# A change to a kernel

A Trainium2 kernel in raw Bass. Each change is traced through the code before it is run; then its result is given, and at the end why.

## The inputs

From the reference program:

~~~python
kernel_name = 'mk_gnn_preln_d2_gnn_r8_1e8d78'
~~~

The reference program's inputs, by name, type and shape:

~~~text
x: float32 [3750, 256]
src: int32 [120000]
dst: int32 [120000]
edge_type_8: int32 [120000]
L0_gnn_conv_weights: float32 [8, 4, 256, 64]
L0_gnn_attn_l: float32 [8, 4, 64]
L0_gnn_attn_r: float32 [8, 4, 64]
L0_gnn_h_bias: float32 [256]
L1_gnn_basis: float32 [4, 256, 256]
L1_gnn_comp: float32 [8, 4]
L1_gnn_loop_w: float32 [256, 256]
L1_gnn_h_bias: float32 [256]
L1_gnn_ln_gamma: float32 [256]
L1_gnn_ln_beta: float32 [256]
~~~

## The kernel

This version passes the check below. Parts that the changes do not touch are left out, as marked.

~~~python
from contextlib import ExitStack
import concourse.bass as bass
import numpy as np
from concourse import mybir
N, E, D, NREL, NH, HD = 3750, 120000, 256, 8, 4, 64
NB = 30
TAIL = N - (NB - 1) * 128
PAIRS = (E + NB * 255) // 256
CH = 2 * PAIRS
G = 32
KT = -(-CH // 128)
PAD = KT * 128 - CH
GROUPS = [(PAD, G - PAD)] + [(k, G) for k in range(G, KT * 128, G)]
SLOTS = E // 128 + NB
TWOS = (SLOTS - NB) // 2 * 2
GROUPS1 = [(k, min(G, SLOTS - k)) for k in range(0, SLOTS, G)]
UNITS = [(k, 2) for k in range(0, TWOS, 2)] + [(k, 1) for k in range(TWOS, SLOTS)]
ENT = 2 * NB + 1
BY_SP = [56 * j + 55 for j in range(17)]
BY_ACT = []
ER, EC = 125, 960
PARTS = (slice(0, 112), slice(112, ER))
EP = E + 128
ROW0 = D + NH
WIDE = NREL * (ROW0 + NH)
CW = 424
FAR = 1048576.0
NEG = -1e30
CUT = 1e31
BIG = float(2.0**100)
F32, I32, BF16, FR = mybir.dt.float32, mybir.dt.int32, mybir.dt.bfloat16, mybir.dt.float32r
UPPER = -4096
ND = 5
CUTS = 15
SIGNS = 21
TURN = 22
ALU = mybir.AluOpType
ACT = mybir.ActivationFunctionType
AX = mybir.AxisListType.X
VE, SE, SYE = mybir.EngineType.DVE, mybir.EngineType.Activation, mybir.EngineType.SP
def program(nc, x, src, dst, et, w0, al, ar, hb0, basis, comp, loopw, hb1, gam, bet, out):
    tab0 = nc.dram_tensor("tab0", [NB * 128 * NREL, ROW0], F32).ap()
    tab1 = nc.dram_tensor("tab1", [NB * 128 * NREL, D], F32).ap()
    w1d = [nc.dram_tensor(f"w1d{i}", [128, 2, 2304], F32).ap() for i in range(2)]
    sdst = nc.dram_tensor("sdst", [EP, 1], F32).ap()
    skey = nc.dram_tensor("skey", [EP, 1], F32).ap()
    okey = nc.dram_tensor("okey", [E], F32).ap()
    place = nc.dram_tensor("place", [N, 1], F32).ap()
    dlt = nc.dram_tensor("dlt", [KT * 128, 128], BF16).ap()
    typ = nc.dram_tensor("typ", [KT * 128, 128], BF16).ap()
    qd = nc.dram_tensor("qd", [KT * 128, 127], F32).ap()
    maskd = nc.dram_tensor("maskd", [6, KT, 4, 4, G], F32).ap()
    rtot = nc.dram_tensor("rtot", [ER], F32).ap()
    ctx = ExitStack()
    with ctx:
        def sb(name, shape, dt=F32):
            return ctx.enter_context(nc.sbuf_tensor(name, shape, dt))
        def sem(name):
            return ctx.enter_context(nc.semaphore(name))
        def over(name, shape, dt, at):
            return nc.alloc_sbuf_tensor_at(name, shape, dt, offset=at)[tuple(slice(None) for _ in shape)]
        X = sb("X", [128, NB, D])
        acc_at = nc.sbuf_base
        ACC = sb("ACC", [128, NB * ROW0])
        z_at = nc.sbuf_base
        Z = sb("Z", [128, 2 * G * ROW0])
        FE = Z[:, :].rearrange("p (s k f) -> p s k f", s=2, f=ROW0)
        STF = Z[:, 0:2 * NREL * ROW0].rearrange("p (s n) -> p s n", s=2)
        ST = [Z[:, a:a + 2 * NREL * ROW0].rearrange("p (s r f) -> p s r f", s=2, f=ROW0) for a in (0, G * ROW0)]
        z0 = 2 * NREL * ROW0
        W0 = Z[:, z0:z0 + 4096].rearrange("p (c n) -> p c n", c=2)
        BAS = Z[:, z0 + 4096:z0 + 6144].rearrange("p (c b o) -> p c b o", c=2, b=4)
        PRD = Z[:, z0 + 6144:z0 + 8192]
        oh_at = nc.sbuf_base
        OHZ = sb("OHZ", [128, 2 * G * 128])
        OH = OHZ[:, :].rearrange("p (s k d) -> p s k d", s=2, d=128)
        ERB = ACC[:, 6656:6656 + NB * 32]
        DLB = OHZ[:, G * 128:].bitcast(BF16).rearrange("p (s k e) -> p s k e", s=2, e=128)
        ALR = (OHZ[:, 4800:6848], Z[:, z0 + 4096:z0 + 6144])
        DN, SN, TN, KN, JN = (OHZ[0:ER, EC * i:EC * (i + 1)] for i in range(5))
        TK = OHZ[:, 4800:5824].rearrange("p (t e) -> p t e", e=128)
        TL = OHZ[:, 5824:6848].rearrange("p (t e) -> p t e", e=128)
        H = OHZ[:, 6848:7360].rearrange("p (s f) -> p s f", s=2)
        H1 = OHZ[:, 6144:6912].rearrange("p (s f) -> p s f", s=3)
        MR = OHZ[0:48, 7360:7872].rearrange("p (g h k) -> p g h k", g=4, h=4)
        er3_at = nc.sbuf_base
        ER3 = sb("ER3", [128, 3, NB * 32], BF16)
        idb = sb("idb", [128, 128], BF16)
        dl_at = nc.sbuf_base
        DL = sb("DL", [128, KT * 128], BF16)
        KI = sb("KI", [128, KT * 128], I32)
        td_at = nc.sbuf_base
        TD = sb("TD", [128, KT, 128])
        TY = TD[:, :, :].rearrange("p t e -> p (t e)").bitcast(BF16).rearrange("p (s c) -> p s c", s=2)
        iob = sb("iob", [128, 128])
        IDX = sb("IDX", [128, 130])
        before, ident, after = IDX[:, 0:128], IDX[:, 1:129], IDX[:, 2:130]
        ones = sb("ones", [128, 128])
        rows = sb("rows", [128, 4, D])
        cmp_ = sb("cmp", [128, 32])
        wel = sb("wel", [128, 2, 64])
        weh = sb("weh", [128, 2, 64], FR)
        wex = sb("wex", [128, 2, 64], FR)
        WH = (over("wh0", [128, 2, WIDE], FR, acc_at), over("wh1", [128, 2, 2048], FR, z_at + 4 * 4160))
        WX = (over("wx0", [128, 2, WIDE], FR, z_at + 4 * z0 + 32768), over("wx1", [128, 2, 2048], FR, z_at))
        WL = (over("wlh", [128, 2, 256], FR, td_at), over("wlx", [128, 2, 256], FR, td_at + 2048))
        HX = (over("hx0", [128, 2, 2, 256], FR, acc_at + 8 * WIDE), over("hx1", [128, 2, 2, 256], FR, z_at + 4 * 12480))
        HXA = over("hxa", [128, 2, ND, 256], FR, dl_at)
        ELB = sb("ELB", [128, ND, 32])
        MT = ACC[:, 5632:7680]
        st6 = sb("st6", [128, NB, 6])
        mv = sb("mv", [128, NB, 2])
        ve = sb("ve", [128, NB])
        sd = sb("sd", [128, NB])
        rs = sb("rs", [128, NB])
        nmr = sb("nmr", [128, NB])
        dn4 = sb("dn4", [128, 2, 4])
        rc4 = sb("rc4", [128, 2, 4])
        H0 = sb("H0", [128, 2, D])
        HM = (H0, OHZ[:, 5632:6144].rearrange("p (s f) -> p s f", s=2))
        sm = sb("sm", [128, 2, NB])
        io30 = sb("io30", [128, NB])
        kid = sb("kid", [128, KT])
        cnp = sb("cnp", [128, 32])
        stt = sb("stt", [128, NB + 1])
        nbf = sb("nbf", [128, NB])
        nbi = sb("nbi", [128, NB], I32)
        nch = sb("nch", [128, NB])
        inc = sb("inc", [128, NB])
        zer = sb("zer", [128, NB])
        bse = sb("bse", [128, NB])
        t830 = sb("t830", [128, KT, NB])
        bk = sb("bk", [128, KT])
        lo = sb("lo", [128, KT])
        off = sb("off", [128, KT])
        offi = sb("offi", [128, KT], I32)
        bkc = sb("bkc", [128, KT])
        bkt = sb("bkt", [KT, 128])
        b260 = sb("b260", [KT, 64], I32)
        b32 = sb("b32", [KT, 64], I32)
        erm_at = nc.sbuf_base
        ERM = sb("ERM", [128, 1024])
        HXL = over("hxl", [128, 2, 256], FR, erm_at + 2048)
        TLB = ERM[:, 0:512].bitcast(BF16).rearrange("p (t e) -> p t e", e=128)
        TYB = ERM[:, 512:1024].bitcast(BF16).rearrange("p (t e) -> p t e", e=128)
        LW = [ERM[:, 512 * i:512 * i + 512].rearrange("p (c o) -> p c o", c=2) for i in range(2)]
        erg_at = nc.sbuf_base
        ERG = sb("ERG", [128, G // 2, 96], BF16)
        TI = OHZ[:, 1920:2944].bitcast(I32).rearrange("p (t e) -> p t e", e=128)
        E61 = ERG[:, :, :].rearrange("p q r -> p (q r)").bitcast(F32)
        t61 = E61[:, 0:KT * ENT].rearrange("p (t e) -> p t e", e=ENT)
        end61, base61, blk61 = (E61[:, KT * ENT + ENT * i:KT * ENT + ENT * i + ENT] for i in range(3))
        off1 = sb("off1", [128, KT])
        offi1 = sb("offi1", [128, KT], I32)
        lo1 = sb("lo1", [128, KT])
        unit_at = bkt[:, :].bitcast(I32)
        TDF = TD[:, :, :].rearrange("p t e -> p (t e)")
        pid = sb("pid", [128, 2], I32)
        own = sb("own", [128, 2])
        key16 = sb("key16", [128, 16])
        pick = sb("pick", [128, 16])
        EV = sb("EV", [128, G * 4])
        E2 = sb("E2", [128, G * 4])
        QQ = sb("QQ", [128, 129])
        FW = sb("FW", [128, 128])
        BW = sb("BW", [128, 128])
        MX = sb("MX", [128, 128])
        ZR = sb("ZR", [128, 128])
        EX = sb("EX", [128, 128])
        PK = sb("PK", [128, 2])
        RV = sb("RV", [1, 2, 128])
        mk_at = nc.sbuf_base
        MK = sb("MK", [1, 6, 128])
        ROWKEY = over("rowkey", [128, KT * 128], I32, er3_at)
        QROWS = [over(f"qs{i}", [128, D], F32, erg_at + 1024 * i) for i in range(3)] + \
                [over(f"qa{i}", [128, D], F32, mk_at + 1024 * i) for i in range(3)]
        MA = sb("MA", [128, 6, KT])
        MB = sb("MB", [128, 4, KT])
        MC = sb("MC", [128, 2, KT])
        sf = sb("sf", [1, 128])
        tb = sb("tb", [1, 128])
        CF = sb("CF", [1, 2, 128])
        CC = sb("CC", [128, 2])
        g4 = sb("g4", [1, 8, 4])
        sp4 = sb("sp4", [1, 4])
        F4 = sb("F4", [128, 4])
        nxi = sb("nxi", [ER, 1], I32)
        nxt = sb("nxt", [ER, 1])
        vio = sb("vio", [1, 1])
        flag = sb("flag", [1, 1], I32)
        qi = ERM[0:ER, 0:256].bitcast(I32).rearrange("p (a q) -> p a q", a=2)
        qf_ = ERM[0:ER, 256:768].rearrange("p (a q) -> p a q", a=4)
        qc = sb("qc", [ER, 8])
        qn = sb("qn", [ER, 2], I32)
        qs = FW[0:ER, 0:60].rearrange("p (a n) -> p a n", a=2)
        PB = [ctx.enter_context(nc.psum_tensor(f"PB{i}", [128, 512], F32)) for i in range(8)]
        q_c, q_a = [sem(f"q_c{i}") for i in range(2)], [sem(f"q_a{i}") for i in range(2)]
        q_l, q_g, q_s, q_p = ([sem(f"q_{n}{i}") for i in range(2)] for n in "lgsp")
        q_0, q_1 = sem("q_0"), sem("q_1")
        def sort_if_needed(e):
            di, dr = qi[:, 1, 0:1], qi[:, 0, 0:ER]
            drf, eq, tree, lower = (qf_[:, i, :] for i in range(4))
            dcf, tot, rank, cnt, new, key, last, pos = (qc[:, i:i + 1] for i in range(8))
            def hold(s, to):
                e.wait_ge(s, to)
                e.sem_inc(q_1, 1)
            def chain(s, base):
                done = [0]
                def link(ins):
                    ins.then_inc(s, 1)
                    done[0] += 1
                    hold(s, base + done[0])
                return link, done
            def total(link, to):
                w = 64
                while w:
                    link(e.tensor_tensor(tree[:, 0:w], tree[:, 0:w], tree[:, w:2 * w], ALU.add))
                    w //= 2
                link(e.tensor_copy(to, tree[:, 0:1]))
            def piece(i, second):
# ... lines 221 to 291 left out
        s_m, s_w1p, s_er, s_dp, s_nx, s_mt, s_mr = (sem(f"s_{n}") for n in ("m", "w1p", "er", "dp", "nx", "mt", "mr"))
        s_tu, s_sc, s_ty, s_es, s_oh, s_pick, s_eg = (sem(f"s_{n}") for n in ("tu", "sc", "ty", "es", "oh", "pick", "eg"))
        s_e2, s_et, s_pk, s_row, s_rv, s_cf, s_cc = (sem(f"s_{n}") for n in ("e2", "et", "pk", "row", "rv", "cf", "cc"))
        s_z, s_fx, s_mx, s_zr, s_xr, s_wt, s_fm1, s_ff, s_ef = (
            sem(f"s_{n}") for n in ("z", "fx", "mx", "zr", "xr", "wt", "fm1", "ff", "ef"))
        s_sr, s_pair, s_add, s_acc, s_o1, s_ge, s_id, s_ap, s_pl = (
# ... lines 298 to 311 left out
        d_dlt, d_qd, d_mk = (sem(f"d_{n}") for n in ("dlt", "qd", "mk"))
        d_tab = [sem(f"d_tab{i}") for i in range(2)]
        d_gm, d_gq = sem("d_gm"), sem("d_gq")
        d_dlb = [sem(f"d_dlb{i}") for i in range(2)]
# ... lines 316 to 322 left out
        NG = len(GROUPS)
        full = (NB - 1) * 128
        XS = ((0, 2), (2, 6), (6, 14), (14, 22), (22, NB - 1))
        NORMS = [(0, 2), (2, 6)] + [(a, a + 3) for a in range(6, NB, 3)]
        NPAIR = CH // 2
        NUNIT = len(UNITS)
        FIN = 11
        def x_of(k):
            return next((i for i, (a, b) in enumerate(XS) if k < b), len(XS))
        def norm_of(b):
            return next(i for i, (a, c) in enumerate(NORMS) if b < c) + 1
        def hx_of(layer, b, i):
            return HXA[:, i, b, :] if layer == 0 and b < ND else HX[layer][:, i, b % 2, :]
        def product_no(layer, b, j):
            if layer == 0 and b < ND:
                return 4 * b + j + 1 if j < 4 else 4 * ND + b + 1
            return 5 * b + j + 1 if layer == 0 else 5 * NB + 4 * b + j + 1
        def last_product(layer, b):
            return product_no(layer, b, 4 if layer == 0 else 3)
        def h_of(layer, b):
            return H[:, b % 2, :] if layer == 0 else H1[:, b % 3, :]
        def reuses_hx(layer, b):
            return b > 1 and (layer == 1 or b >= ND + 2)
        def pair_no(g, q):
            return (GROUPS[g][0] - PAD) // 2 + q
        def units_before(k):
            return sum(a < k for a, n in UNITS)
        def units_of(g):
            k0, n = GROUPS1[g]
            return range(units_before(k0), units_before(k0 + n))
        def quarters(g):
            return -(-GROUPS[g][1] // 8)
        def batch_no(g, c):
            return sum(quarters(i) for i in range(g)) + c // 8
        def halves(g):
            return 2 if GROUPS[g][1] > 4 else 1
        def scored(g, half):
            return sum(halves(i) for i in range(g)) + half + 1
        def all_scored(g):
            return scored(g, halves(g) - 1)
        def mask_loads(g):
            return 1 if GROUPS[g][1] == G else 4
        def added_in_turn(g):
            return 0 if GROUPS[g][1] <= 8 else 9 if g == NG - 1 else 4
        def cuts(g):
            return (6, 10, 14) if g == NG - 1 else (5, 8, 11)
        def landed(layer, g, k):
            if layer == 0:
                return d_fe[g % 2][0], sum(16 * GROUPS[i][1] for i in range(g % 2, g + 1, 2))
            before = sum(16 * GROUPS[i][1] for i in range(g % 2, NG, 2)) if k == 0 else 0
            return d_fe[g % 2][k], before + sum(16 * (part(i, c) == k) for i in range(g % 2, g + 1, 2) for c in range(GROUPS1[i][1])
                                               if not direct(GROUPS1[i][0] + c))
        def part(g, c):
            return c // 4 if g == len(GROUPS1) - 1 else c // 8
        def direct(k):
            return k in BY_SP or k in BY_ACT
        def place_of(k):
            by = BY_SP if k in BY_SP else BY_ACT
            i = by.index(k)
            return 3 * (by is BY_ACT) + i % 3, i // 3
        def unit_of(k):
            return next(u for u, (a, n) in enumerate(UNITS) if a <= k < a + n)
        def rows_of(g, k):
            c = GROUPS1[g][0] + k
            return QROWS[place_of(c)[0]][:, :] if direct(c) else FE[:, g % 2, k, 0:D]
        def row_loads(e, engine, by, i, first, last):
            c = by[i]
            slot, use = place_of(c)
            if i >= 3:
                e.wait_ge(s_pair, NPAIR + unit_of(by[i - 3]) + 1)
            for p in range(first, last, 16):
                at = nc.values_load_multi_w_load_instructions(
                    ROWKEY[c % 128:c % 128 + 1, c // 128 * 128 + p:c // 128 * 128 + p + 16], engines=[engine],
                    min_val=0, max_val=NB * 128 * NREL - 1, skip_runtime_bounds_check_because=
                    "a key is 8 times a node plus a type, or one of the padding's below 30000")[1]
                for r, v in enumerate(at):
                    e.dma_start(QROWS[slot][p + r:p + r + 1, :], tab1[bass.ds(v, 1), :]).then_inc(d_q[slot], 16)
        def alone(b):
            return b % 5 in (0, 2)
        def so_far(b, kind):
            return sum(alone(k) == kind for k in range(b + 1))
        class Order:
            def __init__(self, own):
                self.own, self.count, self.past = own, {}, []
            def of(self, s=None):
                s = s or self.own
                self.count[s.num] = n = self.count.get(s.num, 0) + 1
                self.past = [(s, n), *self.past[:1]]
                return s, 1
            def last(self, k=1):
                return self.past[k - 1]
        def head_rows(n):
            return (lambda t: t.rearrange("p (h k) -> p h k", h=4),
                    lambda t: t.rearrange("p (h k) -> p h k", h=4)[:, :, 0],
                    lambda t: t.rearrange("p (h k) -> p h k", h=4)[:, :, n - 1])
# ... lines 418 to 420 left out
        def bank(p):
            return PB[rings[0][p % 4] if p < NPAIR else rings[1][(p - NPAIR) % 5]]
        def features(t, j):
            return t[:, 2 * ROW0 * j:2 * ROW0 * (j + 1)].rearrange("p (r f) -> p r f", f=ROW0)[:, :, 0:D]
        def two(t):
            return t.rearrange("p (r f) -> p r f", f=D)
        def heads(t):
            return t[:, :, 0:NREL * ROW0].rearrange("p c (r f) -> p c r f", f=ROW0)[:, :, :, D:ROW0]
        def stores(layer, b):
            return 16 * (NB // 2 * layer + b // 2 + 2 * layer * (b % 2))
        def by_chunk(t):
            return t.rearrange("(t p) -> p t", p=128)
# ... lines 433 to 435 left out
        def _(sp):
            def load_x(i):
                a, b = XS[i]
                sp.dma_start(X[:, a:b, :], x[a * 128:b * 128, :].rearrange("(b p) f -> p b f", p=128)).then_inc(d_x[i], 16)
# ... lines 440 to 470 left out
            for layer in range(2):
                to = (tab0, tab1)[layer].rearrange("(b p r) f -> b p r f", p=128, r=NREL)
                for b in range(NB):
# ... lines 474 to 486 left out
                    if b == NB - 1:
                        sp.wait_ge(s_e0, i + 1)
                        first, second = ((0, 3), (3, 6)) if layer == 0 else ((0, 4), (4, 6))
                        for k, rel in ((1, first), (3 - layer, second)):
                            sp.wait_ge(s_ev, 3 * i + k)
                            sp.dma_start(to[b][:, rel[0]:rel[1], :], ST[layer][:, b % 2, rel[0]:rel[1], 0:(ROW0, D)[layer]]
                                         ).then_inc(d_tab[b % 2], 16)
                        sp.wait_ge(s_ev, 3 * i + 3)
                        if layer == 0:
                            sp.wait_ge(s_tl, i + 1)
                        sp.dma_start(to[b][:, 6:8, :], ST[layer][:, b % 2, 6:8, 0:(ROW0, D)[layer]]).then_inc(d_tab[b % 2], 16)
                        continue
                    sp.wait_ge(s_ev, 3 * i + 3)
# ... lines 500 to 503 left out
                    width = D if layer == 1 or late else ROW0
                    sp.dma_start(to[b][:, :, 0:width], ST[layer][:, b % 2, :, 0:width]).then_inc(d_tab[b % 2], 16)
                    if layer == 0:
                        load_behind(b)
# ... lines 508 to 530 left out
                def load_targets(g):
                    k0, n = GROUPS[g]
                    sp.dma_start(DLB[:, g % 2, 0:n, :].rearrange("p k e -> p (k e)"),
                                 dlt[k0:k0 + n, :].rearrange("(o k) e -> o (k e)", o=1).to_broadcast([128, n * 128])
                                 ).then_inc(d_dlb[g % 2], 16)
                def load_types(g):
                    k0, n = GROUPS[g]
                    a = -(-n // 8)
                    sp.dma_start(TY[0:32 * a, g % 2, 0:128 * n // a],
                                 typ[k0:k0 + n, :].rearrange("(a k) e -> a (k e)", a=a).unsqueeze(1).to_broadcast([a, 32, 128 * n // a])
                                 ).then_inc(d_ty[g % 2], 16)
                def load_masks(g):
                    k0, n = GROUPS[g]
                    w = 4 // mask_loads(g)
                    for h in range(0, 4, w):
                        sp.dma_start(MK[:, :, n * h:n * h + n * w],
                                     maskd[:, k0 // 128, k0 % 128 // G, h:h + w, k0 % G:k0 % G + n].rearrange("(o i) h k -> o i (h k)", o=1)).then_inc(d_gm, 16)
                def load_steps(g):
                    k0, n = GROUPS[g]
                    sp.dma_start(QQ[0:4 * n, 1:128],
                                 qd[k0:k0 + n, :].unsqueeze(0).to_broadcast([4, n, 127])).then_inc(d_gq, 16)
# ... lines 552 to 562 left out
                for g in range(NG):
# ... lines 564 to 568 left out
                    if g + 2 < NG:
                        sp.wait_ge(s_sc, all_scored(g))
                        load_targets(g + 2)
                        sp.wait_ge(s_ty, all_scored(g))
                        load_types(g + 2)
                for c in range(2):
# ... lines 575 to 580 left out
            for i in range(2):
                sp.wait_ge(d_tab[i], 16 * (NB + 4 * i))
            sp.wait_ge(s_rk, 1)
            sp.wait_ge(s_sc, all_scored(NG - 1))
            for i in range(len(BY_SP)):
                row_loads(sp, SYE, BY_SP, i, 0, 128)
            for b in range(4, NB - 1, 5):
                sp.wait_ge(s_ap, so_far(b, True))
# ... lines 589 to 599 left out
        def _(pool):
# ... lines 601 to 682 left out
            for i in range(2):
                pool.wait_ge(d_tab[i], 16 * (NB // 2 + 2 * i))
                pool.wait_ge(d_w1[i], 32)
            for g in range(NG):
# ... lines 687 to 701 left out
            for i in range(2):
                pool.wait_ge(d_tab[i], 16 * (NB + 4 * i))
            pool.wait_ge(*o.last())
            for g in range(len(GROUPS1)):
# ... lines 706 to 711 left out
        def _(dv):
# ... lines 713 to 726 left out
            def norm_scale(a, b, no):
                dv.wait_ge(*o.last())
                dv.tensor_scalar(ve[:, a:b], mv[:, a:b, 1], 1e-5, None, ALU.add).then_inc(*o.of(s_ve))
                dv.wait_ge(s_sd, no)
                dv.reciprocal(rs[:, a:b], sd[:, a:b]).then_inc(*o.of())
                dv.wait_ge(*o.last())
                dv.scalar_tensor_tensor(nmr[:, a:b], mv[:, a:b, 0], -1.0, rs[:, a:b], ALU.mult,
                                        ALU.mult).then_inc(*o.of(s_nm))
            def first_stats(k):
                dv.wait_ge(d_x[x_of(k)], 16)
                dv.wait_ge(*o.last(2))
                dv.bn_stats(st6[:, k, :], X[:, k, :]).then_inc(*o.of())
                dv.wait_ge(*o.last())
                dv.bn_aggr(mv[:, k, :], st6[:, k, :]).then_inc(*o.of())
            def first_norm(i):
                a, b = NORMS[i]
                for k in range(a, b):
                    first_stats(k)
                norm_scale(a, b, i + 1)
            def split(raw, rest, tmp):
                dv.wait_ge(*o.last())
                dv.tensor_scalar(tmp.bitcast(I32), raw.bitcast(I32), UPPER, None, ALU.bitwise_and).then_inc(*o.of(s_wm))
                dv.wait_ge(*o.last())
                dv.tensor_tensor(rest, raw, tmp, ALU.subtract).then_inc(*o.of(s_wx))
            def flat(t):
                return t.rearrange("p c n -> p (c n)")
# ... lines 753 to 765 left out
            def fold(i):
                a, c, u = i // 4, i // 2 % 2, i % 2
                n, w = slice(1024 * u, 1024 * u + 1024), 32 * a + 16 * u
                dv.wait_ge(s_fm, i + 1)
                dv.wait_ge(*o.last(2))
                dv.tensor_reduce(wel[:, c, w:w + 16], PRD[:, n].rearrange("p (n d) -> p n d", d=HD), AX,
                                 ALU.add).then_inc(*o.of(s_fr))
            def first_columns(layer, b):
                s, i = b % 2, NB * layer + b
                dv.wait_ge(s_mm, product_no(layer, b, 0))
                if b > 1:
                    dv.wait_ge(d_tab[s], stores(layer, b))
                dv.wait_ge(*o.last(2))
                if layer == 0 and b >= ND:
# ... lines 780 to 782 left out
            def split_weights(c, half):
                raw = (PRD, W0[:, 0, :])[c][:, 1024 * half:1024 * half + 1024]
                up = (W0[:, 1, :], BAS[:, :, :, :].rearrange("p c b o -> p (c b o)"))[c][:, 1024 * half:1024 * half + 1024]
                dv.wait_ge(s_w1p, c + 1)
                dv.tensor_scalar(up.bitcast(I32), raw.bitcast(I32), UPPER, None, ALU.bitwise_and).then_inc(*o.of())
                dv.wait_ge(*o.last())
                dv.tensor_tensor(raw, raw, up, ALU.subtract).then_inc(*o.of(s_ws if half else None))
            def split_loop():
                raw, up = (t.rearrange("p c o -> p (c o)") for t in LW)
                dv.wait_ge(d_lw, 16)
                dv.wait_ge(*o.last(2))
                dv.tensor_scalar(up.bitcast(I32), raw.bitcast(I32), UPPER, None, ALU.bitwise_and).then_inc(*o.of())
                dv.wait_ge(*o.last())
                dv.tensor_tensor(raw, raw, up, ALU.subtract).then_inc(*o.of(s_lw))
            def units_first():
                def on(ins):
                    ins.then_inc(*o.of())
                    dv.wait_ge(*o.last())
                def over_chunks(t):
                    return t.unsqueeze(1).to_broadcast([128, KT, ENT])
# ... lines 803 to 916 left out
                def over_chunks(t):
                    return t[:, :].unsqueeze(1).to_broadcast([128, KT, NB])
# ... lines 919 to 1022 left out
            def weights(j):
                n = slice(512 * j, 512 * j + 512)
                dv.wait_ge(d_w[j], 16)
                for c in range(2):
                    i = 2 * j + c
                    if j > 1:
                        dv.wait_ge(s_wh, i - 3)
                    split(two(W0[:, c, n]), features(WX[0][:, c, :], j), two(MT[:, 512 * (i % 4):512 * (i % 4) + 512]))
# ... lines 1031 to 1086 left out
            def load_places(g):
                k0, n = GROUPS[g]
                at = nc.values_load_multi_w_load_instructions(
                    b260[k0 // 128:k0 // 128 + 1, k0 % 128 // 2:(k0 % 128 + n) // 2], engines=[VE],
                    min_val=0, max_val=(NB - 1) * ROW0, skip_runtime_bounds_check_because=
                    "the number of the block is clamped to NB - 1 on the chip")[1]
                for i, v in enumerate(at):
                    places[pair_no(g, i)] = v
# ... lines 1095 to 1103 left out
            def add(i, width, done):
                a = ACC[:, bass.ds(places[i], width)]
                previous = o.last()
                dv.wait_ge(s_pair, done + i + 1)
                dv.tensor_tensor(a, a, bank(done + i)[:, 0:width], ALU.add).wait_op(*previous, "sem-ge").then_inc(*o.of(s_add))
            def types(g):
                n = GROUPS[g][1]
                rows_, w = 32 * -(-n // 8), 64 * min(n, 8)
                dv.wait_ge(d_ty[g % 2], 16 * (g // 2 + 1))
                for i in range(0, 128 * min(n, 8), 512):
                    dv.wait_ge(s_sc, scored(g, i // 512))
                    dv.scalar_tensor_tensor(ERM[0:rows_, i:i + min(512, 2 * w - i)], TY[0:rows_, g % 2, i:i + min(512, 2 * w - i)], own[0:rows_, 1:2],
                                            PB[2 + i // 512][0:rows_, 0:min(512, 2 * w - i)], ALU.is_equal, ALU.mult).then_inc(*o.of(s_ty))
            def onehot0(g, c):
                k0, n = GROUPS[g]
                w = min(8, n - c)
                if g:
                    dv.wait_ge(s_pair, min(pair_no(g - 1, c // 2 + 4), pair_no(g, 0)))
                dv.tensor_tensor(OH[:, 0, c:c + w, :], DL[:, k0 + c:k0 + c + w].unsqueeze(2).to_broadcast([128, w, 128]),
                                 (iob[:, :] if c and g == NG - 1 else lanes).unsqueeze(1).to_broadcast([128, w, 128]), ALU.is_equal).then_inc(*o.of(s_oh))
            def scale_rows(g, c):
                s, n = g % 2, GROUPS[g][1]
                w = min(8, n - c)
                f = FE[:, s, c:c + w, 0:D].rearrange("p k (h d) -> p k h d", h=4)
                weights = PB[5][:, 256:256 + 4 * n].rearrange("p (h k) -> p k h", h=4)[:, c:c + w, :]
                dv.wait_ge(*o.last(2))
                dv.tensor_tensor(f, f, weights.unsqueeze(3).to_broadcast([128, w, 4, HD]),
                                 ALU.mult).then_inc(*o.of(s_sr))
            def attend(g):
# ... lines 1133 to 1164 left out
                L, B = RV[:, 0, 0:R], RV[:, 1, 0:R]
# ... lines 1166 to 1210 left out
                dv.tensor_copy(FE[:, s, 0:n, D:ROW0],
                               PB[5][:, 256:256 + R].rearrange("p (h k) -> p k h", h=4)).then_inc(*o.of(s_ef))
            def rescale(g):
                at = places[pair_no(g, 0)]
# ... lines 1215 to 1300 left out
            def onehot(g):
                k0, n = GROUPS1[g]
                if g >= 2:
                    dv.wait_ge(s_pair, NPAIR + units_before(k0 - G))
                dv.tensor_tensor(OH[:, g % 2, 0:n, :], DL[:, k0:k0 + n].unsqueeze(2).to_broadcast([128, n, 128]),
                                 lanes.unsqueeze(1).to_broadcast([128, n, 128]), ALU.is_equal).then_inc(*o.of(s_o1))
            dv.wait_ge(s_mm, 9 * NB)
            dv.wait_ge(s_hi, 2 * NB)
            dv.wait_ge(*o.last())
            dv.wait_ge(s_kt, KT + 4)
            dv.tensor_copy(lanes, iob[:, :]).then_inc(*o.of())
            dv.tensor_copy(shift, rows[:, 3, :]).then_inc(*o.of())
            dv.tensor_copy(gamma, rows[:, 2, :]).then_inc(*o.of())
            dv.wait_ge(*o.last())
            onehot(0)
            onehot(1)
            def own_rest(b):
                t, m = PB[4][:, 0:D], ERM[:, 256:512]
                dv.wait_ge(s_tr, 2 * NB + b + 1)
                dv.wait_ge(*o.last())
                dv.tensor_scalar(m.bitcast(I32), t.bitcast(I32), UPPER, None, ALU.bitwise_and).then_inc(*o.of(s_hm))
                dv.wait_ge(*o.last())
                dv.tensor_tensor(HXL[:, 1, :], t, m, ALU.subtract).then_inc(*o.of(s_lo))
            def own_product(b):
                a = ACC[:, ROW0 * b:ROW0 * b + D]
                dv.wait_ge(s_mm, 9 * NB + b + 1)
                dv.wait_ge(*o.last())
                dv.tensor_tensor(a, a, PB[4][:, D:2 * D], ALU.add).then_inc(*o.of(s_tl))
            for g in range(len(GROUPS1)):
                if g == NB:
                    own_product(g - 1)
                for n in (2, 1):
                    units = [u for u in units_of(g) if UNITS[u][1] == n]
                    for i in range(0, len(units), 16):
                        load_units(units[i:i + 16])
                        for u in units[i:i + 16]:
                            add(u, D, NPAIR)
                            if u - units_of(g)[0] == 3 and 0 < g < NB:
                                own_product(g - 1)
                            if u - units_of(g)[0] == 7 and g < NB:
                                own_rest(g)
                if g < NB:
                    dv.wait_ge(s_h, 2 * NB + g + 1)
                    dv.tensor_tensor(X[:, g, :], X[:, g, :], shift, ALU.add).then_inc(*o.of())
                if g + 2 < len(GROUPS1):
                    onehot(g + 2)
            def stats(first):
                for b in range(first, first + 10):
                    dv.wait_ge(s_ge, b + 1)
                    dv.wait_ge(*o.last(2))
                    dv.bn_stats(st6[:, b, :], ACC[:, ROW0 * b:ROW0 * b + D]).then_inc(*o.of())
                    dv.wait_ge(*o.last())
                    dv.bn_aggr(mv[:, b, :], st6[:, b, :]).then_inc(*o.of())
            stats(0)
            stats(10)
            dv.wait_ge(s_ge, NB)
            dv.wait_ge(*o.last())
            dv.tensor_scalar(mv[:, 20:NB, 0], sm[:, 0, 20:NB], 1.0 / D, None, ALU.mult).then_inc(*o.of())
            dv.tensor_scalar(sm[:, 1, 20:NB], sm[:, 0, 20:NB], -1.0 / D, None, ALU.mult).then_inc(*o.of(s_nmean))
            norm_scale(0, 10, FIN + NB)
            for first in range(0, NB, 10):
                if first == 0:
                    norm_scale(10, 20, FIN + NB + 1)
                blocks = range(first, first + 10)
                for b in (b for b in blocks if alone(b)):
                    i, a = so_far(b, True) - 1, ACC[:, ROW0 * b:ROW0 * b + D]
                    dv.wait_ge(*o.last(2))
                    dv.scalar_tensor_tensor(a, a, mv[:, b, 0:1], gamma, ALU.subtract, ALU.mult).then_inc(*o.of())
                    if i > 3:
                        dv.wait_ge(s_wt, NG + i - 3)
                    dv.wait_ge(*o.last(2))
                    dv.tensor_scalar(diag[i % 4][:, :], ident[:, :], rs[:, b:b + 1], None, ALU.mult).then_inc(*o.of(s_zr))
                for b in (b for b in blocks if not alone(b)):
                    a = ACC[:, ROW0 * b:ROW0 * b + D]
                    dv.wait_ge(s_id, so_far(b, False))
                    dv.tensor_tensor(a, a, gamma, ALU.mult).then_inc(*o.of(s_first))
                if first == 10:
                    dv.wait_ge(s_sq, 10)
                    dv.wait_ge(*o.last())
                    dv.tensor_scalar(mv[:, 20:NB, 1], mv[:, 20:NB, 1], 1.0 / D, None, ALU.mult).then_inc(*o.of())
                    norm_scale(20, NB, FIN + NB + 2)
        @block.scalar
        def _(ac):
            o = Order(o_act)
            def root(a, b, no):
                ac.wait_ge(s_ve, no)
                ac.activation(sd[:, a:b], ve[:, a:b], ACT.Sqrt).then_inc(*o.of(s_sd))
            def relu(layer, b):
                s, i = b % 2, NB * layer + b
                ac.wait_ge(s_nm, norm_of(b) if layer == 0 else FIN + b)
                if layer == 0 and b > 1:
                    ac.wait_ge(s_tr, i - 1)
                if layer == 1 and b > 2:
                    ac.wait_ge(s_tl, i - 2)
                ac.activation(h_of(layer, b), X[:, b, :], ACT.Relu, bias=nmr[:, b:b + 1],
                              scale=rs[:, b:b + 1]).then_inc(*o.of(s_h))
            def upper(layer, b):
                s, i = b % 2, NB * layer + b
                ac.wait_ge(s_hm, i + 1)
                if reuses_hx(layer, b):
                    ac.wait_ge(s_mm, last_product(layer, b - 2))
                ac.activation(hx_of(layer, b, 0), HM[layer][:, s, :], ACT.Copy).then_inc(*o.of(s_hi))
            def columns(layer, b, j):
                s, i = b % 2, NB * layer + b
                ac.wait_ge(s_mm, product_no(layer, b, j))
                if b > 1:
                    ac.wait_ge(d_tab[s], stores(layer, b))
                if layer == 0 and b >= ND:
                    ac.activation(STF[:, s, CW * j:CW * j + CW], PB[j][:, 0:CW], ACT.Copy).then_inc(*o.of(s_ev))
                else:
                    ac.activation(ST[layer][:, s, 2 * j:2 * j + 2, 0:D], PB[j][:, :].rearrange("p (r f) -> p r f", r=2),
                                  ACT.Copy).then_inc(*o.of(s_ev))
            root(0, 2, 1)
            for layer in range(2):
                for b in range(2):
                    if layer == 1:
                        root(b, b + 1, FIN + b)
                    relu(layer, b)
                    if layer == 1 and b == 0:
                        upper(layer, 0)
                for i in range(2 if layer == 1 else 0):
                    ac.wait_ge(s_pt, KT + i + 3)
                    ac.activation(TDF[:, 512 * i:512 * i + 512], PB[4 + i][:, :], ACT.Copy).then_inc(*o.of(s_kt))
                for j in range(4 if layer == 0 else 0):
                    n = slice(512 * j, 512 * j + 512)
                    for c in range(2):
                        i = 2 * j + c
                        ac.wait_ge(s_wm, i + 1)
                        ac.activation(features(WH[0][:, c, :], j), two(MT[:, 512 * (i % 4):512 * (i % 4) + 512]), ACT.Copy).then_inc(*o.of(s_wh))
                    if j in (0, 2):
                        upper(layer, j // 2)
                for b in range(NB):
                    columns(layer, b, 1)
                    if b + 1 < NB and (b or layer):
                        upper(layer, b + 1)
                    columns(layer, b, 2)
                    columns(layer, b, 3)
                    if layer == 0 and ND <= b < ND + 10:
                        if b == ND:
                            ac.wait_ge(s_fr, 8)
                            ac.wait_ge(s_key, 3)
                        for k in (1 + 2 * (b - ND), 2 + 2 * (b - ND)):
                            ac.wait_ge(*o.last(2))
                            ac.activation(OHZ[0:ER, 4800 + EC * (1 - k % 2):5760 + EC * (1 - k % 2)], JN, ACT.Sign, bias=inc[0:ER, k:k + 1], scale=-1.0,
                                          accum_out=cnp[0:ER, k:k + 1]).then_inc(*o.of(s_sg if k == SIGNS - 1 else None))
                    if layer == 0 and b == 0:
                        root(2, 6, 2)
                    if layer == 0 and b == ND - 1:
                        ac.wait_ge(s_wm, 9)
                        ac.activation(weh[:, :, :].rearrange("p c n -> p (c n)"), MT[:, 0:128], ACT.Copy).then_inc(*o.of(s_wh))
                        up = MT[:, 0:128].rearrange("p (c n) -> p c n", c=2)
                        ac.activation(heads(WH[0]), up[:, :, 0:32].rearrange("p c (r h) -> p c r h", h=4), ACT.Copy).then_inc(*o.of(s_wh))
                        ac.activation(WH[0][:, :, NREL * ROW0:WIDE], up[:, :, 32:64], ACT.Copy).then_inc(*o.of(s_wh))
                    if layer == 1 and b + 2 < NB:
                        root(b + 2, b + 3, FIN + b + 2)
                    if b + 2 < NB:
                        relu(layer, b + 2)
                    if layer == 0 and b >= 3 and b % 3 == 0 and b + 3 < NB:
                        root(b + 3, b + 6, 3 + (b - 3) // 3)
                if layer == 1:
                    break
                def turned(g):
                    d = DLB[:, g % 2, 0:GROUPS[g][1], :].rearrange("p k e -> p (k e)")
                    ac.wait_ge(d_dlb[g % 2], 16 * (g // 2 + 1))
                    ac.activation(d, d, ACT.Abs, bias=kid[:, 0:1], scale=-1.0).then_inc(*o.of())
                    ac.wait_ge(*o.last())
                    ac.activation(d, d, ACT.Relu, bias=ones[:, 0:1], scale=-1.0).then_inc(*o.of(s_tu))
                def stage(g):
                    k0, n = GROUPS[g]
                    at = nc.values_load_multi_w_load_instructions(
                        b32[k0 // 128:k0 // 128 + 1, k0 % 128 // 2:(k0 % 128 + n) // 2], engines=[SE],
                        min_val=0, max_val=(NB - 1) * 32, skip_runtime_bounds_check_because=
                        "the number of the block is clamped to NB - 1 on the chip")[1]
                    if g:
                        ac.wait_ge(s_sc, all_scored(g - 1))
                    for q in range(n // 2):
                        ac.activation(ERG[:, q, :].rearrange("p (i r) -> p i r", i=3), ER3[:, :, bass.ds(at[q], 32)],
                                      ACT.Copy).then_inc(*o.of(s_eg if q == n // 2 - 1 else None))
                turned(0)
                ac.wait_ge(s_er, 1)
                ac.wait_ge(s_blk, 1)
                stage(0)
                for g in range(NG):
                    k0, n = GROUPS[g]
                    R = 4 * n
                    if g + 1 < NG:
                        turned(g + 1)
                        stage(g + 1)
                    ac.wait_ge(s_z, g + 1)
                    ac.activation(fe, fz, ACT.Exp).then_inc(*o.of(s_fx))
                    ac.wait_ge(s_zr, g + 1)
                    ac.activation(EX[0:R, :], ZR[0:R, :], ACT.Exp).then_inc(*o.of(s_xr))
                ac.activation(sm[:, 0, 0:1], ones[:, 0:1], ACT.Sqrt).then_inc(*o.of())
                ac.wait_ge(s_oh, batch_no(NG - 1, G))
                for i in range(2):
                    ac.wait_ge(s_pt, KT + i + 1)
                    ac.activation(DL[:, 512 * i:512 * i + 512], PB[2 + i][:, :], ACT.Copy).then_inc(*o.of(s_kt))
            def own_rows(b):
                if b:
                    ac.wait_ge(s_tr, 2 * NB + b)
                ac.activation(ERM[:, 0:256], X[:, b, :], ACT.Relu, bias=nmr[:, b:b + 1], scale=rs[:, b:b + 1]).then_inc(*o.of(s_h))
            ac.wait_ge(s_pt, KT + 4)
            ac.wait_ge(s_rk, 1)
            own_rows(0)
            for b in range(NB):
                ac.wait_ge(s_hm, 2 * NB + b + 1)
                if b:
                    ac.wait_ge(s_mm, 9 * NB + b)
                ac.activation(HXL[:, 0, :], ERM[:, 256:512], ACT.Copy).then_inc(*o.of(s_hi))
                if b + 1 < NB:
                    own_rows(b + 1)
            ac.activation(sm[:, 0, 0:1], ones[:, 0:1], ACT.Gelu).then_inc(*o.of())
            ac.wait_ge(s_tl, 3 * NB)
            ac.wait_ge(s_add, NPAIR + NUNIT)
            for b in range(NB):
                a = ACC[:, ROW0 * b:ROW0 * b + D]
                if b < 20:
                    ac.activation(a, a, ACT.Gelu).then_inc(*o.of(s_ge))
                else:
                    ac.activation(a, a, ACT.Gelu, accum_out=sm[:, 0, b:b + 1]).then_inc(*o.of(s_ge))
            def scaled(first):
                ac.wait_ge(s_nm, FIN + NB + first // 10)
                for b in range(first, first + 10):
                    a = ACC[:, ROW0 * b:ROW0 * b + D]
                    if not alone(b):
                        ac.activation(a, a, ACT.Identity, bias=nmr[:, b:b + 1], scale=rs[:, b:b + 1]).then_inc(*o.of(s_id))
            def taken(first):
                for b in range(first, first + 10):
                    if alone(b):
                        i = so_far(b, True) - 1
                        ac.wait_ge(s_wt, NG + i + 1)
                        ac.activation(X[:, b, :], PB[1 + i % 4][:, 0:D], ACT.Copy).then_inc(*o.of(s_ap))
            root(0, 10, FIN + NB)
            root(10, 20, FIN + NB + 1)
            scaled(0)
            ac.wait_ge(s_nmean, 1)
            for b in range(20, NB):
                if b >= 22:
                    ac.wait_ge(s_sq, b - 21)
                ac.activation(H0[:, b % 2, :], ACC[:, ROW0 * b:ROW0 * b + D], ACT.Square, bias=sm[:, 1, b:b + 1],
                              accum_out=mv[:, b, 1:2]).then_inc(*o.of(s_sq))
            taken(0)
            scaled(10)
            taken(10)
            root(20, NB, FIN + NB + 2)
            scaled(20)
            taken(20)
        @block.tensor
        def _(pe):
            def flip(layer, b):
                s, i = b % 2, NB * layer + b
                pe.wait_ge(s_h, i + 1)
                if b > 1:
                    pe.wait_ge(s_lo, i - 1)
                pe.transpose(PB[6 + s][:, 0:128], h_of(layer, b)[:, 0:128], ident[:, :])
                pe.transpose(PB[6 + s][:, 128:256], h_of(layer, b)[:, 128:256], ident[:, :]).then_inc(s_tr, 1)
            def product(upper, lower, to, parts):
                for i, hx in enumerate((upper, lower)):
                    for c in range(2):
                        for u in range(2 - i):
                            last = pe.matmul(to, hx[:, 128 * c:128 * c + 128], parts[u](c),
                                             start=(i == 0 and c == 0 and u == 0), stop=(i == 1 and c == 1))
                last.then_inc(s_mm, 1)
            def columns(layer, b, j):
                i = NB * layer + b
                if b == 0 and layer == 0:
                    pe.wait_ge(s_wh, 2 * j + 2)
                    pe.wait_ge(s_wx, 2 * j + 2)
                if b == 0 and layer == 1 and j > 1:
                    pe.wait_ge(s_kt, KT + j - 1)
                if b == 0 and layer == 1 and j == 0:
                    pe.wait_ge(d_wj[0], 16)
                    pe.wait_ge(d_wj[1], 16)
                if b == ND and layer == 0 and j == 0:
                    pe.wait_ge(s_wh, 11)
                    pe.wait_ge(s_wx, 11)
                if j == 0:
                    pe.wait_ge(s_hi, i + 1)
                    pe.wait_ge(s_lo, i + 1)
                if b and j == 0:
                    pe.wait_ge(s_e0, i)
                elif j == 4:
                    pe.wait_ge(s_tl, b)
                elif b:
                    pe.wait_ge(s_ev, 3 * (i - 1) + j)
                both = WH[layer], WX[layer]
                if layer == 1:
                    n, parts = 512, [lambda c, w=w: w[:, c, 512 * j:512 * j + 512] for w in both]
                elif b < ND:
                    n, parts = 512, [lambda c, w=w: features(w[:, c, :], j) for w in both]
                else:
                    n = min(CW, WIDE - CW * j)
                    parts = [lambda c, w=w: w[:, c, CW * j:CW * j + n] for w in both]
                product(hx_of(layer, b, 0), hx_of(layer, b, 1), PB[j][:, 0:n], parts)
            def rest(b):
                if b == 0:
                    pe.wait_ge(s_wh, 9)
                    pe.wait_ge(s_wx, 9)
                else:
                    pe.wait_ge(s_tl, b - 1)
                product(hx_of(0, b, 0), hx_of(0, b, 1), PB[4 + b % 2][:, 0:64], [lambda c, w=w: w[:, c, :] for w in (weh, wex)])
            pair = 0
            def weigh(g, k, n, width, slot):
                nonlocal pair
                if 4 <= pair < NPAIR:
                    pe.wait_ge(s_add, pair - 3)
                if pair >= NPAIR + 5:
                    pe.wait_ge(s_add, pair - 4)
                p = bank(pair)[:, 0:width]
                for i in range(n):
                    rows_ = rows_of(g, k + i) if width == D else FE[:, g % 2, k + i, 0:width]
                    last = pe.matmul(p, OH[:, slot, k + i, :], rows_, start=(i == 0), stop=(i == n - 1))
                last.then_inc(s_pair, 1)
                pair += 1
            pe.wait_ge(s_const, 1)
            flip(0, 0)
            for b in range(NB):
                columns(0, b, 0)
                columns(0, b, 1)
                if b + 1 < NB:
                    flip(0, b + 1)
                columns(0, b, 2)
                columns(0, b, 3)
                if b >= ND:
                    columns(0, b, 4)
                elif b == ND - 1:
                    for k in range(ND):
                        rest(k)
                if b == CUTS:
                    pe.wait_ge(s_cn, 1)
                    pe.wait_ge(s_sg, 1)
                    pe.matmul(PB[5][:, 256:288], ones[0:ER, :], cnp[0:ER, 0:32], start=True, stop=True).then_inc(s_cs, 1)
                if b in (CUTS + 2, CUTS + 5):
                    i = (b - CUTS) // 5
                    pe.wait_ge(s_bkc, i + 1)
                    pe.transpose(PB[5][0:KT, 256 + 128 * i:384 + 128 * i], bkc[:, :], ident[:, :]).then_inc(s_bt, 1)
                if 0 <= b - TURN < KT:
                    t = b - TURN
                    pe.wait_ge(s_loc, 1)
                    pe.wait_ge(d_off, 16 * 2 * KT)
                    if t:
                        pe.wait_ge(s_kt, t)
                    else:
                        pe.wait_ge(s_blk, 1)
                    pe.transpose(PB[5][:, 256:384], TL[:, t, :], ident[:, :])
                    pe.transpose(PB[5][:, 384:512], TK[:, t, :], ident[:, :]).then_inc(s_pt, 1)
            def scores(g, half):
                k0, n = GROUPS[g]
                if half == 0:
                    pe.wait_ge(s_eg, g + 1)
                    if g == 0:
                        pe.wait_ge(s_ev, 3 * NB)
                        pe.wait_ge(s_tl, NB)
                for m in (2 * half, 2 * half + 1):
                    for a in range(-(-n // 8)):
                        q = 4 * a + m
                        if q >= n // 2:
                            continue
                        for i in range(3):
                            last = pe.matmul(PB[2 + half][32 * a:32 * a + 32, 256 * (m % 2):256 * (m % 2) + 256],
                                             ERG[:, q, 32 * i:32 * i + 32],
                                             DLB[:, g % 2, 2 * q:2 * q + 2, :].rearrange("p k e -> p (k e)"),
                                             start=(i == 0), stop=(i == 2))
                last.then_inc(s_sc, 1)
            def select(g):
                n = GROUPS[g][1]
                parts = -(-n // 8)
                pe.wait_ge(s_ty, all_scored(g))
                if g == 0:
                    pe.wait_ge(s_pick, 1)
                for j in range(min(n, 8)):
                    to = PB[4][:, 128:256].rearrange("p (a k h) -> p a k h", a=4, h=4)[:, 0:parts, j, :]
                    last = pe.matmul(to, ERM[0:32 * parts, 128 * j:128 * j + 128],
                                     pick[0:32 * parts, 0:4 * parts].rearrange("p (a h) -> p a h", h=4), start=True, stop=True)
                last.then_inc(s_es, 1)
            def late(g, a, b):
                for q in range(a, min(b, GROUPS[g][1] // 2)) if g >= 0 else ():
                    if q % 4 == 0:
                        pe.wait_ge(s_oh if q else s_sr, batch_no(g, 2 * q) + 1)
                        if q and g == NG - 1:
                            pe.wait_ge(s_sr, batch_no(g, 2 * q) + 1)
                    weigh(g, 2 * q, 2, ROW0, 0)
            pe.wait_ge(s_minus, 1)
            pe.wait_ge(s_const, 2)
            pe.wait_ge(s_m, 1)
            dl, co, no, none = MB[:, 1, :], MA[:, 4, :], MK[0:1, 0, 0:KT], MK[0:1, 1, 0:KT]
            pe.matmul(PB[5][:, 256:256 + KT], before, dl, start=True, stop=False)
            pe.matmul(PB[5][:, 257:256 + KT], MX[:, :], dl[:, 0:KT - 1], start=False, stop=False)
            pe.matmul(PB[5][:, 256:256 + KT], ident[0:1, :], no, start=False, stop=True).then_inc(s_dp, 1)
            pe.wait_ge(s_m, 3)
            pe.matmul(PB[5][:, 264:264 + KT], after, co, start=True, stop=False)
            pe.matmul(PB[5][:, 264:263 + KT], ZR[:, :], co[:, 1:KT], start=False, stop=False)
            pe.matmul(PB[5][:, 264:264 + KT], ident[0:1, :], none, start=False, stop=True).then_inc(s_nx, 1)
            pe.wait_ge(s_m, 4)
            pe.transpose(PB[5][0:48, 384:512], MA[:, :, :].rearrange("p i t -> p (i t)"), ident[:, :]).then_inc(s_mt, 1)
            for half in range(halves(0)):
                scores(0, half)
            select(0)
            pe.wait_ge(s_acc, 1)
            for g in range(NG):
                k0, n = GROUPS[g]
                R = 4 * n
                pe.wait_ge(s_e2, g + 1)
                pe.transpose(PB[4][0:R, 0:128], E2[:, 0:R], ident[:, :]).then_inc(s_et, 1)
                late(g - 1, 4, cuts(g)[0])
                pe.wait_ge(s_pk, g + 1)
                pe.transpose(PB[5][0:1, 0:R], PK[0:R, 0:1], ident[0:R, 0:R])
                pe.transpose(PB[5][0:1, 128:128 + R], PK[0:R, 1:2], ident[0:R, 0:R]).then_inc(s_row, 1)
                late(g - 1, *cuts(g)[0:2])
                pe.wait_ge(s_cf, g + 1)
                pe.matmul(PB[4][0:R, 256:257], CF[:, 0, 0:R], ones[0:1, 0:1], start=True, stop=True)
                pe.matmul(PB[4][0:R, 257:258], CF[:, 1, 0:R], ones[0:1, 0:1], start=True, stop=True).then_inc(s_cc, 1)
# ... lines 1713 to 1743 left out
            def own_flip(b):
                pe.wait_ge(s_h, 2 * NB + b + 1)
                pe.wait_ge(s_tl, 2 * NB + b)
                pe.transpose(PB[4][:, 0:128], ERM[:, 0:128], ident[:, :])
                pe.transpose(PB[4][:, 128:256], ERM[:, 128:256], ident[:, :]).then_inc(s_tr, 1)
            def own_product(b):
                if b == 0:
                    pe.wait_ge(d_wj[2], 16)
                    pe.wait_ge(d_wj[3], 16)
                pe.wait_ge(s_hi, 2 * NB + b + 1)
                pe.wait_ge(s_lo, 2 * NB + b + 1)
                product(HXL[:, 0, :], HXL[:, 1, :], PB[4][:, D:2 * D], [lambda c, w=w: w[:, c, :] for w in WL])
# ... lines 1756 to 1778 left out
_INS = ['x', 'src', 'dst', 'edge_type_8', 'L0_gnn_conv_weights', 'L0_gnn_attn_l', 'L0_gnn_attn_r', 'L0_gnn_h_bias',
        'L1_gnn_basis', 'L1_gnn_comp', 'L1_gnn_loop_w', 'L1_gnn_h_bias', 'L1_gnn_ln_gamma', 'L1_gnn_ln_beta']
def kernel(**inputs):
# ... lines 1782 to 1785 left out
    for name in _INS:
# ... lines 1787 to 1791 left out
        args.append(nc.dram_tensor(f"in_{name}", a.shape, mybir.dt.from_np(a.dtype), kind="ExternalInput").ap())
    o = nc.dram_tensor("out_0", (N, D), F32, kind="ExternalOutput").ap()
# ... lines 1794 to 1797 left out
~~~

## The check

Each version is built for the chip and then run in the instruction-level simulator with its race detector on. The run must end, and the outputs must be finite and agree with the reference within bounds. A version can fail by a data race, a semaphore race, a deadlock, NaN or inf, wrong values, a read of memory that it has not written, or a refusal by the build. The simulator fills memory that was never written with NaN and refuses most reads of bytes that still belong to an earlier tile.

## Change 1, to the kernel above

~~~diff
--- before.py
+++ after.py
@@ -17,7 +17,7 @@
 UNITS = [(k, 2) for k in range(0, TWOS, 2)] + [(k, 1) for k in range(TWOS, SLOTS)]
 ENT = 2 * NB + 1
 BY_SP = [56 * j + 55 for j in range(17)]
-BY_ACT = []
+BY_ACT = [64 * j + 37 for j in range(15)]
 ER, EC = 125, 960
 PARTS = (slice(0, 112), slice(112, ER))
 EP = E + 128
@@ -1502,6 +1502,11 @@
             ac.wait_ge(s_pt, KT + 4)
             ac.wait_ge(s_rk, 1)
             own_rows(0)
+            for i in range(2):
+                ac.wait_ge(d_tab[i], 16 * (NB + 4 * i))
+            ac.wait_ge(s_sc, all_scored(NG - 1))
+            ac.wait_ge(s_ef, NG)
+            row_loads(ac, SE, BY_ACT, 0, 0, 128)
             for b in range(NB):
                 ac.wait_ge(s_hm, 2 * NB + b + 1)
                 if b:
@@ -1509,6 +1514,8 @@
                 ac.activation(HXL[:, 0, :], ERM[:, 256:512], ACT.Copy).then_inc(*o.of(s_hi))
                 if b + 1 < NB:
                     own_rows(b + 1)
+                if b + 2 < NB:
+                    row_loads(ac, SE, BY_ACT, (b + 2) // 2, b % 2 * 64, b % 2 * 64 + 64)
             ac.activation(sm[:, 0, 0:1], ones[:, 0:1], ACT.Gelu).then_inc(*o.of())
             ac.wait_ge(s_tl, 3 * NB)
             ac.wait_ge(s_add, NPAIR + NUNIT)
~~~

### Trace

1. Hunks in order.
- Hunk 1: `BY_ACT` goes from empty to 15 slots, 37, 101, ..., 933. It feeds `direct`, `place_of`, `rows_of` and `landed`, and so `QROWS[3..5]` and `d_q[3..5]`.
- Hunk 2: after `own_rows(0)`, ScalarE waits on `d_tab`, `s_sc` and `s_ef`, then issues 128 row DMAs for slot 37.
- Hunk 3: iterations b = 0..27 each issue 64 row DMAs.

2. Constants. PAIRS = 127650 // 256 = 498, CH = 996, KT = 8, PAD = 28, NG = 1 + 31 = 32. SLOTS = 937 + 30 = 967 and TWOS = 936. The last new slot, 933, lies in unit 466 with slot 932. Can a slot be in both lists? 56j + 55 = 64i + 37 needs 64i - 56j = 18, and 8 does not divide 18. All direct slots are odd, so no unit holds two.

3. Loop trips. At b=0, i=1, rows 0..63; at b=1, i=1, rows 64..127. At b=14, i=8, first half. At b=27, i=14, rows 64..127. With i=0 issued before the loop, every entry is loaded in full once and `by[14]` is the last valid index.

4. Destination bytes. `QROWS` 3..5 start at `mk_at`, `mk_at + 1024` and `mk_at + 2048`, with D fp32 = 1024 bytes each. `MK` is [1, 6, 128] fp32 = 3072 bytes, and the allocator reserves those on all partitions. The three overlays end exactly at its end, so `MA` is untouched. No allocation grows.

5. Can a row land while a mask is still in use? `load_masks` writes `MK` only for the NG attention groups. Its printed PE readers are the early `no` and `none` matmuls. The group reads belong to the partly omitted `attend`, whose last printed instruction increments `s_ef`; the new `ac.wait_ge(s_ef, NG)` reaches 32 after the final one. An `MK` read in omitted `rescale` or `finish` cannot be excluded, but no printed line has one.

6. Source bytes. `tab1` is written by SP DMAs. With `16 * (NB + 4 * i)`, ScalarE waits for 480 and 544. Even blocks give 15 stores per layer; odd blocks give 15 plus two extra for b=29, so 30 and 34 stores. These are full totals, so partial completions of overlapping stores cannot meet them early. `ROWKEY` is guarded by the existing `ac.wait_ge(s_rk, 1)`, the same signal SP takes before its register loads.

7. Slot reuse. i=3 reuses `QROWS[3]` after `s_pair >= NPAIR + unit_of(37) + 1` = 498 + 18 + 1 = 517, the completion of the matmul pair that read it. The second half repeats the wait. Only PE increments `s_pair` in printed code. Each use adds 128 × 16 = 2048 to its own `d_q` semaphore, and a later use cannot begin before PE consumed the earlier. The PE wait and the declaration of `d_q` are in omitted lines; six buffers and `3 * (by is BY_ACT)` fit a six-way declaration.

8. Could ScalarE and PE wait in a circle? Slot 37 is in group 1. Its load needs only events that precede the second aggregation. For i, slot 64i + 37 is unit 2 of group 2i + 1, and its last half follows ScalarE iteration b = 2i - 1. PE's five-bank ring makes DVE past unit 3 of group 2i by then. That DVE point includes `own_product(2i - 1)`, which needs the `HXL` upper copy from exactly that ScalarE iteration. `own_rows(b + 1)` then needs only the flip of b, which preceded that product. The circle does not close.

9. Does the reuse wait hold ScalarE too long? At b=14, i=8 it waits for by[5] = 357, unit 178 in group 11, three groups behind. At b=27, i=14 it waits for slot 741 in group 23. Neither depends on a future ScalarE product.

10. GPSIMD counts. `landed` leaves out direct slots. The `fetch` body is omitted, yet its counting partner uses the same `direct`. The last group, 960..966, has no direct slot, so its parts by four stay unchanged.

11. Legality. The Trainium skill's DMA page permits plain DMAs from ScalarE as HWDGE. Each is one 1024-byte row with matching fp32 dtypes, far below the descriptor limit. Sixteen register values per load equals what `stage` already loads on this engine for n=32.

12. No fault follows from printed lines. The riskiest access is the first write of `QROWS[3..5]` over `MK`, closed by `ac.wait_ge(s_ef, NG)`; later writes are closed by the `s_pair` wait. Remaining doubt is in the omitted `d_q`, `fetch` and `finish` lines. The forecast is a pass.

Verdict before the run: it passes the check (chance of passing: 80 in 100).

### Result

The version passed the check. It also gave the right result on a Trainium2 chip.

## Why change 1 passed

A near version failed with a data race:

~~~text
RaceCondition: Single-core race (core 0)
WRITE(qs0_60) without proper synchronization with prior op WRITE(qs0_60) that updates d_q0 to 2064, but this WRITE only waited on d_q0 >= 2048. Both are SDMA packets (numbered per (queue, engine) ring, over the whole run, in the order their producers registered them): prior is packets on HWDGE queue of Activation (qActDynamicHW) engines 0 (#384 on engine 0); current is packets on HWDGE queue of SP (qSPDynamicHW) engines 0 (#627 on engine 0): different DMA queues, and nothing but a waited semaphore orders packets across queues. Remedy: wait the earlier DMA's semaphore before issuing the later o [cut]
[cut]
~~~

From that version to this one:

~~~diff
--- before.py
+++ after.py
@@ -18,5 +18,5 @@
 ENT = 2 * NB + 1
 BY_SP = [56 * j + 55 for j in range(17)]
-BY_ACT = [64 * j + 31 for j in range(15)]
+BY_ACT = [64 * j + 37 for j in range(15)]
 ER, EC = 125, 960
 PARTS = (slice(0, 112), slice(112, ER))
~~~

Each direct slot must have one loader and one buffer. `direct(k)` accepts either list, but `place_of(k)` tests `by = BY_SP if k in BY_SP else BY_ACT`, so a slot in both lists always maps to an SP buffer. The line that keeps this right is `BY_ACT = [64 * j + 37 for j in range(15)]`. A clash would need 64i + 37 = 56j + 55, so 64i - 56j = 18, which 8 does not divide.

The near version has `64 * j + 31`. There 8i - 7j = 3 gives i = j = 3, slot 223, and i = 10, j = 11, slot 671. On slot 223 both calls of `row_loads` get buffer `QROWS[0]`, named `qs0`, and both increment `d_q[0]`. The first SP use, slot 55, brings it to 128 × 16 = 2048. Activation's first further row makes 2064, and SP's row write had waited only on 2048. That is the message's pair: two HWDGE queues writing `qs0_60`. The `s_pair` waits inside `row_loads` do not order the two loaders: for slot 223 SP waits for the unit of `BY_SP[0]`, slot 55, which read `QROWS[0]`, while Activation waits for the unit of its own `BY_ACT[0]`, slot 31, which read `QROWS[3]`.

The deciding rule is in the message, that nothing but a waited semaphore orders packets across queues. The Trainium skill's DMA page agrees. That slot 223 is the clash is computed from the code.

The trace in hindsight. The forecast was right. Step 2 decided it: "8 does not divide 18" is exactly what separates this version from the near one, although the last step ranked the overlay on `MK` as riskier and did not name the shared buffer that `place_of` would give a duplicate. Recounted: `s_pair` 517 for slot 37, `d_tab` 480 and 544, slot 357 in unit 178 and group 11, slot 741 in group 23. Step 5 rested on left-out parts of `attend`, `rescale` and `finish`, steps 7 and 10 on the unseen `d_q` waits and `fetch`, and step 8 on unseen PE issue order. The passing simulator run settles those doubts for the checker; for the chip there is only the correct result reported.

To carry over. When a second engine gets its own list of slots to load, solve for a slot common to both lists over their full ranges, and follow what the lookup returns for it: a duplicate sends both queues to one buffer and one semaphore.
